# A change to a kernel

A Trainium2 kernel in Tile for eight cores. Each change is traced through the code before it is run; then its result is given, and at the end why.

## The inputs

From the reference program:

~~~python
kernel_name = 'mk_seq_preln_d1_jaxref_r4_cc7249'
~~~

The reference program's inputs, by name, type and shape, before any split over the cores:

~~~text
L0_attn_x: bfloat16 [16, 512, 256]
L0_attn_Wq: bfloat16 [256, 256]
L0_attn_bq: bfloat16 [256]
L0_attn_Wk: bfloat16 [256, 256]
L0_attn_bk: bfloat16 [256]
L0_attn_Wv: bfloat16 [256, 256]
L0_attn_bv: bfloat16 [256]
L0_attn_Wo: bfloat16 [256, 256]
L0_ffn_router_w: bfloat16 [8, 256]
L0_ffn_router_b: bfloat16 [8]
L0_ffn_temperature: bfloat16 [1]
L0_ffn_wg: bfloat16 [8, 256, 512]
L0_ffn_wp: bfloat16 [8, 256, 512]
L0_ffn_wo: bfloat16 [8, 512, 256]
~~~

## The kernel

This version passes the check below.

~~~python
from concourse import mybir
from concourse.masks import make_identity
FP = mybir.dt.float32
BF = mybir.dt.bfloat16
U32 = mybir.dt.uint32
A = mybir.ActivationFunctionType
O = mybir.AluOpType
X = mybir.AxisListType.X
def input_shard_spec():
    return {"L0_attn_x": (("core_a", "core_b", "hbm"), None, None)}
def kernel(tc, ins, outs):
    nc = tc.nc
    v, s, g_, pe = nc.vector, nc.scalar, nc.gpsimd, nc.tensor
    x = ins["L0_attn_x"]
    out = outs[0]
    ALL = [list(range(8))]
    with tc.sbuf_pool(name="const", bufs=1) as cp, tc.sbuf_pool(name="work", bufs=2) as wp_, \
            tc.psum_pool(name="psc", bufs=2) as psc, tc.psum_pool(name="pv", bufs=1) as ppv, \
            tc.psum_pool(name="pm", bufs=3) as pm:
        xs = cp.tile([128, 8, 256], BF, name="xs")
        for b in range(2):
            nc.sync.dma_start(out=xs[:, 4 * b:4 * b + 4, :], in_=x[b].rearrange("(c p) e -> p c e", p=128))
        wqk_n = {}
        for nm in ("q", "k"):
            t = cp.tile([128, 4, 256], BF, name=f"wn{nm}")
            g_.memset(t[:], 0.0)
            src = ins["L0_attn_W" + nm][:, :].rearrange("(g i d) e -> i d g e", g=4, i=4)
            for i in range(4):
                nc.sync.dma_start(out=t[32 * i:32 * i + 16, :, :], in_=src[i])
            wqk_n[nm] = t
        wv_n = cp.tile([128, 2, 256], BF, name="wvn")
        nc.sync.dma_start(out=wv_n[:], in_=ins["L0_attn_Wv"][:, :].rearrange("(c p) e -> p c e", p=128))
        wo_n = cp.tile([128, 2, 16, 16], BF, name="won")
        nc.sync.dma_start(out=wo_n[:].rearrange("p c h d -> p c (h d)"), in_=ins["L0_attn_Wo"][:, :].rearrange("(c p) e -> p c e", p=128))
        bqk = {}
        for nm in ("q", "k"):
            t = cp.tile([128, 4], BF, name=f"b{nm}")
            g_.memset(t[:], 0.0)
            src = ins["L0_attn_b" + nm][:].rearrange("(g i d) -> i d g", g=4, i=4)
            for i in range(4):
                nc.sync.dma_start(out=t[32 * i:32 * i + 16, :], in_=src[i])
            bqk[nm] = t
        bv = cp.tile([128, 256], BF, name="bv")
        nc.sync.dma_start(out=bv[:], in_=ins["L0_attn_bv"][:].partition_broadcast(128))
        rb = cp.tile([128, 8], BF, name="rb")
        nc.sync.dma_start(out=rb[:], in_=ins["L0_ffn_router_b"][:].partition_broadcast(128))
        tmp = cp.tile([128, 1], BF, name="tmp")
        nc.sync.dma_start(out=tmp[:], in_=ins["L0_ffn_temperature"][:].partition_broadcast(128))
        rw_n = cp.tile([8, 256], BF, name="rwn")
        nc.sync.dma_start(out=rw_n[:], in_=ins["L0_ffn_router_w"][:, :])
        wg = cp.tile([128, 8, 2, 512], BF, name="wg")
        wpp = cp.tile([128, 8, 2, 512], BF, name="wpp")
        wo = cp.tile([128, 8, 4, 256], BF, name="wo")
        for e in range(8):
            nc.sync.dma_start(out=wg[:, e], in_=ins["L0_ffn_wg"][e].rearrange("(c p) f -> p c f", p=128))
            nc.sync.dma_start(out=wpp[:, e], in_=ins["L0_ffn_wp"][e].rearrange("(c p) f -> p c f", p=128))
            nc.sync.dma_start(out=wo[:, e], in_=ins["L0_ffn_wo"][e].rearrange("(c p) f -> p c f", p=128))
        ident = cp.tile([128, 128], BF, name="ident")
        make_identity(nc, ident[:])
        identf = cp.tile([128, 128], FP, name="identf")
        v.tensor_copy(identf[:], ident[:])
        ones = cp.tile([128, 128], FP, name="ones")
        v.memset(ones[:], 1.0)
        epsc = cp.tile([128, 4], FP, name="epsc")
        v.memset(epsc[:], -0.5)
        io8i = cp.tile([128, 8], mybir.dt.int32, name="io8i")
        g_.iota(io8i[:], pattern=[[1, 8]], base=0, channel_multiplier=0)
        io8 = cp.tile([128, 8], FP, name="io8")
        v.tensor_copy(io8[:], io8i[:])
        invT = cp.tile([128, 1], FP, name="invT")
        v.tensor_scalar(invT[:], tmp[:], 0.1, None, O.max)
        v.reciprocal(invT[:], invT[:])
        bqkf = {}
        for nm in ("q", "k"):
            t = cp.tile([128, 4], FP, name=f"bf{nm}")
            v.tensor_copy(t[:], bqk[nm][:])
            bqkf[nm] = t
        sel4 = cp.tile([128, 4, 32], BF, name="sel4")
        v.tensor_copy(sel4[:].rearrange("p a b -> p (a b)"), ident[:])
        augq = cp.tile([128, 512], BF, name="augq")
        augk = cp.tile([128, 512], BF, name="augk")
        v.memset(augq[:], 0.0)
        v.memset(augk[:], 0.0)
        def rowsum(dst, r):
            v.tensor_reduce(dst, sel4[:, :, r:r + 1].rearrange("p a b -> p (a b)"), X, O.add)
        ind = cp.tile([128, 4], FP, name="ind")
        for r in (16, 17, 18):
            rowsum(ind[:, r - 16:r - 15], r)
        v.tensor_copy(augq[:, 0:1], ind[:, 0:1])
        v.tensor_copy(augq[:, 511:512], ind[:, 1:2])
        v.tensor_scalar(augk[:], augk[:], ind[:, 2:3], None, O.add)
        v.tensor_scalar(augk[:, 511:512], ind[:, 0:1], -4.0e9, ind[:, 2:3], O.mult, O.add)
        v.tensor_scalar(augk[:, 0:1], ind[:, 1:2], -4.0e9, ind[:, 2:3], O.mult, O.add)
        aug = {"q": augq, "k": augk}
        sel = cp.tile([128, 4], BF, name="sel")
        v.tensor_copy(sel[:], sel4[:, :, 16:17].rearrange("p a b -> p (a b)"))
        wT = {}
        for nm in ("q", "k"):
            t = cp.tile([128, 2, 4, 128], BF, name=f"wT{nm}")
            for gi in range(4):
                pt = pm.tile([128, 2, 128], BF, name="ptw", tag="mm")
                for c in range(2):
                    pe.transpose(pt[:, c, :], wqk_n[nm][:, gi, 128 * c:128 * c + 128], ident[:])
                s.copy(t[:, :, gi, :], pt[:])
            wT[nm] = t
        wvT = cp.tile([128, 2, 256], BF, name="wvT")
        for c in range(2):
            pt = pm.tile([128, 2, 128], BF, name="ptv", tag="mm")
            for f in range(2):
                pe.transpose(pt[:, f, :], wv_n[:, f, 128 * c:128 * c + 128], ident[:])
            s.copy(wvT[:, c, :], pt[:].rearrange("p a b -> p (a b)"))
        wo_p = cp.tile([128, 2, 16, 32], BF, name="wop")
        g_.memset(wo_p[:], 0.0)
        for c in range(2):
            g_.tensor_copy(wo_p[:, c, :, 0:16], wo_n[:, c])
        woT = cp.tile([128, 4, 256], BF, name="woT")
        for gi in range(4):
            pt = pm.tile([128, 2, 128], BF, name="pto", tag="mm")
            for c in range(2):
                pe.transpose(pt[:, c, :], wo_p[:, c, 4 * gi:4 * gi + 4, :].rearrange("p a b -> p (a b)"), ident[:])
            s.copy(woT[:, gi, :], pt[:].rearrange("p a b -> p (a b)"))
        rwT = cp.tile([128, 2, 8], BF, name="rwT")
        ptr = pm.tile([128, 2, 8], BF, name="ptr", tag="mm")
        for c in range(2):
            pe.transpose(ptr[:, c, :], rw_n[:, 128 * c:128 * c + 128], ident[0:8, 0:8])
        v.tensor_copy(rwT[:], ptr[:])
        def layernorm(src, dst):
            st = wp_.tile([128, 4, 6], FP, name="st")
            mv = wp_.tile([128, 4, 2], FP, name="mv")
            rs = wp_.tile([128, 4], FP, name="rs")
            for c in range(4):
                v.bn_stats(st[:, c, :], src[:, c, :])
                v.bn_aggr(mv[:, c, :], st[:, c, :])
            g_.tensor_scalar(rs[:], mv[:, :, 1:2].rearrange("p a b -> p (a b)"), 1e-5, None, O.add)
            g_.tensor_tensor(rs[:], rs[:], epsc[:], O.pow)
            for c in range(4):
                v.tensor_scalar(dst[:, c, :], src[:, c, :], mv[:, c, 0:1], rs[:, c:c + 1], O.subtract, O.mult)
        def transpose_tok(src, dst):
            for e in range(2):
                pt = pm.tile([128, 512], BF, name="ptx", tag="mm")
                for c in range(4):
                    pe.transpose(pt[:, 128 * c:128 * c + 128], src[:, c, 128 * e:128 * e + 128], ident[:])
                v.tensor_copy(dst[:, e, :], pt[:])
        qT, kT, vA = [], [], []
        for b in range(2):
            xn = wp_.tile([128, 4, 256], BF, name="xn", bufs=1)
            layernorm(xs[:, 4 * b:4 * b + 4], xn)
            xT = wp_.tile([128, 2, 512], BF, name="xT", bufs=1)
            transpose_tok(xn, xT)
            qt = cp.tile([128, 4, 512], BF, name=f"qt{b}")
            kt = cp.tile([128, 4, 512], BF, name=f"kt{b}")
            va = cp.tile([128, 4, 16, 32], BF, name=f"va{b}")
            g_.memset(va[:, :, :, 16:32], 1.0)
            for gi in range(4):
                for nm, dst in (("k", kt), ("q", qt)):
                    ps = pm.tile([128, 512], FP, name="psq", tag="mm")
                    for c in range(2):
                        pe.matmul(ps[:], wT[nm][:, c, gi, :], xT[:, c, :], start=c == 0, stop=c == 1)
                    v.scalar_tensor_tensor(dst[:, gi, :], ps[:], bqkf[nm][:, gi:gi + 1], aug[nm][:], O.add, O.add)
                if gi == 0:
                    for t in range(4):
                        ps = pm.tile([128, 256], FP, name="psv", tag="mm")
                        for c in range(2):
                            pe.matmul(ps[:], xT[:, c, 128 * t:128 * t + 128], wvT[:, c, :], start=c == 0, stop=c == 1)
                        v.tensor_tensor(va[:, t, :, 0:16], ps[:].rearrange("p (h d) -> p h d", h=16),
                                        bv[:].rearrange("p (h d) -> p h d", h=16), O.add)
            qT.append(qt)
            kT.append(kt)
            vA.append(va)
        mine = [cp.tile([128, 1024], BF, name=f"mine{b}") for b in range(2)]
        every = [cp.tile([128, 8, 1024], BF, name=f"every{b}") for b in range(2)]
        post = []
        def attention(b):
            raw = wp_.tile([128, 4, 512], BF, name="raw")
            att = wp_.tile([128, 4, 512], BF, name="att")
            for gi in range(4):
                po = ppv.tile([128, 512], FP, name="po", tag="po")
                pts = {}
                for pr in range(2):
                    for kc in range(4):
                        ps = psc.tile([128, 2, 512], FP, name="ps", tag="ps")
                        for j in range(2):
                            r = 32 * (2 * pr + j)
                            pe.matmul(ps[:, j, :], kT[b][r:r + 32, gi, 128 * kc:128 * kc + 128], qT[b][r:r + 32, gi, :],
                                      start=True, stop=True, tile_position=(r, 0))
                        p = wp_.tile([128, 2, 512], BF, name="p", bufs=8)
                        s.activation(p[:], ps[:], A.Exp, scale=0.25)
                        pts[pr, kc] = p
                for kc in range(4):
                    for i in range(4):
                        pe.matmul(po[32 * i:32 * i + 32, :], vA[b][:, kc, 4 * gi + i, :], pts[i // 2, kc][:, i % 2, :],
                                  start=kc == 0, stop=kc == 3, tile_position=(0, 32 * i))
                v.tensor_copy(raw[:, gi, :], po[:])
                psm = pm.tile([128, 4, 4], FP, name="psm", tag="mm")
                for t in range(4):
                    pe.matmul(psm[:, t, :], raw[:, gi, 128 * t:128 * t + 128], sel[:], start=True, stop=True)
                rcf = wp_.tile([128, 4, 4], FP, name="rcf")
                rc = wp_.tile([128, 16, 32], BF, name="rc")
                v.reciprocal(rcf[:], psm[:])
                g_.tensor_copy(rc[:], rcf[:].rearrange("p a b -> p (a b)").unsqueeze(2).to_broadcast([128, 16, 32]))
                pb = pm.tile([128, 512], FP, name="pb", tag="mm")
                for t in range(4):
                    pe.matmul(pb[:, 128 * t:128 * t + 128], rc[:, 4 * t:4 * t + 4, :].rearrange("p a b -> p (a b)"), ident[:],
                              start=True, stop=True)
                v.tensor_tensor(att[:, gi, :], pb[:], raw[:, gi, :], O.mult)
            return att
        def after(b, att):
            x1 = wp_.tile([128, 4, 256], FP, name="x1")
            for h in range(2):
                ps = pm.tile([128, 2, 256], FP, name="pswo", tag="mm")
                for t2 in range(2):
                    t = 2 * h + t2
                    for gi in range(4):
                        pe.matmul(ps[:, t2, :], att[:, gi, 128 * t:128 * t + 128], woT[:, gi, :], start=gi == 0, stop=gi == 3)
                v.tensor_tensor(x1[:, 2 * h:2 * h + 2, :], ps[:], xs[:, 4 * b + 2 * h:4 * b + 2 * h + 2, :], O.add)
            xn = wp_.tile([128, 4, 256], BF, name="xn2")
            layernorm(x1, xn)
            xT = wp_.tile([128, 2, 512], BF, name="x2T")
            transpose_tok(xn, xT)
            acc = wp_.tile([128, 4, 256], FP, name="acc")
            g_.tensor_tensor(acc[:], x1[:], xn[:], O.add)
            pl = pm.tile([128, 4, 8], FP, name="pl", tag="mm")
            for t in range(4):
                for c in range(2):
                    pe.matmul(pl[:, t, :], xT[:, c, 128 * t:128 * t + 128], rwT[:, c, :], start=c == 0, stop=c == 1)
            def wt(nm, shape=(128, 4, 8), dt=FP):
                return wp_.tile(list(shape), dt, name=nm)
            def b4(a):
                return a.unsqueeze(2).to_broadcast([128, 4, 8])
            def b8(a):
                return a.unsqueeze(1).to_broadcast([128, 4, 8])
            L = wt("L")
            v.tensor_tensor(L[:], pl[:], b8(rb[:]), O.add)
            rm = wt("rm", (128, 4))
            v.tensor_reduce(rm[:], L[:], X, O.max)
            v.tensor_tensor(L[:], L[:], b4(rm[:]), O.subtract)
            pt = pm.tile([32, 128], FP, name="pt32", tag="mm")
            pe.transpose(pt[:], L[:].rearrange("p a b -> p (a b)"), identf[:])
            cm = wt("cm", (32, 1))
            v.tensor_reduce(cm[:], pt[:], X, O.max)
            pt1 = pm.tile([1, 32], FP, name="pt1", tag="mm")
            pe.transpose(pt1[:], cm[:], identf[0:32, 0:32])
            cm1 = wt("cm1", (1, 8))
            v.tensor_reduce(cm1[:], pt1[:].rearrange("p (a b) -> p b a", a=4), X, O.max)
            pcm = pm.tile([128, 8], FP, name="pcm", tag="mm")
            pe.matmul(pcm[:], ones[0:1, :], cm1[:], start=True, stop=True)
            v.tensor_tensor(L[:], L[:], b8(pcm[:]), O.subtract)
            K = wt("K")
            s.activation(K[:], L[:], A.Exp, scale=invT[:])
            rs = wt("rsk", (128, 4))
            cs = wt("csk", (128, 8))
            for it in range(3):
                v.tensor_reduce(rs[:], K[:], X, O.add)
                v.reciprocal(rs[:], rs[:])
                v.tensor_tensor(K[:], K[:], b4(rs[:]), O.mult)
                pc = pm.tile([128, 4, 8], FP, name="pc", tag="mm")
                pe.matmul(pc[:].rearrange("p a b -> p (a b)"), ones[:], K[:].rearrange("p a b -> p (a b)"), start=True, stop=True)
                v.tensor_reduce(cs[:], pc[:].rearrange("p a b -> p b a"), X, O.add)
                v.reciprocal(cs[:], cs[:])
                v.tensor_tensor(K[:], K[:], b8(cs[:]), O.mult)
            v.tensor_reduce(rs[:], K[:], X, O.add)
            v.tensor_scalar(rs[:], rs[:], 1e-8, None, O.add)
            v.reciprocal(rs[:], rs[:])
            v.tensor_tensor(K[:], K[:], b4(rs[:]), O.mult)
            m8 = wt("m8")
            ix = wt("ix", dt=U32)
            for t in range(4):
                v.max(m8[:, t, :], K[:, t, :])
                v.max_index(ix[:, t, :], m8[:, t, :], K[:, t, :])
            ixf = wt("ixf", (128, 4, 2))
            v.tensor_copy(ixf[:], ix[:, :, 0:2])
            v.tensor_tensor(rs[:], m8[:, :, 0], m8[:, :, 1], O.add)
            v.tensor_scalar(rs[:], rs[:], 1e-8, None, O.add)
            v.reciprocal(rs[:], rs[:])
            o1 = wt("o1")
            o2 = wt("o2")
            v.tensor_tensor(o1[:], b8(io8[:]), b4(ixf[:, :, 0]), O.is_equal)
            v.tensor_tensor(o2[:], b8(io8[:]), b4(ixf[:, :, 1]), O.is_equal)
            v.tensor_tensor(o1[:], o1[:], o2[:], O.add)
            v.tensor_tensor(o1[:], o1[:], K[:], O.mult)
            gw = wt("gw")
            v.tensor_tensor(gw[:], o1[:], b4(rs[:]), O.mult)
            return xT, acc, gw
        def moe(b, xT, acc, gw):
            for e in range(8):
                hT = wp_.tile([128, 4, 512], BF, name="hT")
                for f in range(4):
                    pg = pm.tile([128, 512], FP, name="pg", tag="mm")
                    pp = pm.tile([128, 512], FP, name="pp", tag="mm")
                    for c in range(2):
                        pe.matmul(pg[:], wg[:, e, c, 128 * f:128 * f + 128], xT[:, c, :], start=c == 0, stop=c == 1)
                    for c in range(2):
                        pe.matmul(pp[:], wpp[:, e, c, 128 * f:128 * f + 128], xT[:, c, :], start=c == 0, stop=c == 1)
                    rg = wp_.tile([128, 512], BF, name="rg", bufs=2)
                    if b == 0:
                        v.tensor_scalar(rg[:], pg[:], 0.0, None, O.max)
                    else:
                        s.activation(rg[:], pg[:], A.Relu)
                    v.tensor_tensor(hT[:, f, :], pp[:], rg[:], O.mult)
                for h in range(2):
                    py = pm.tile([128, 2, 256], FP, name="py", tag="mm")
                    for t2 in range(2):
                        t = 2 * h + t2
                        for f in range(4):
                            pe.matmul(py[:, t2, :], hT[:, f, 128 * t:128 * t + 128], wo[:, e, f, :], start=f == 0, stop=f == 3)
                    for t2 in range(2):
                        t = 2 * h + t2
                        dst = mine[b][:].rearrange("p (t d) -> p t d", t=4)[:, t, :] if e == 7 else acc[:, t, :]
                        v.scalar_tensor_tensor(dst, py[:, t2, :], gw[:, t, e:e + 1], acc[:, t, :], O.mult, O.add)
        def send(b):
            with tc.collective(replica_groups=ALL, shared_outs=[every[b][:]], sems=1) as cc:
                (recv,) = cc.sems
                cc.remote_dma_broadcast_einops(every[b][:], mine[b][:], remote_sem=recv, repeat="R p f -> S p R f")
                cc.wait_inc(recv, 16, acquire=[every[b][:]])
            for r in range(8):
                nc.sync.dma_start(out=out[2 * r + b].rearrange("(t p) d -> p t d", p=128),
                                  in_=every[b][:, r, :].rearrange("p (t d) -> p t d", t=4))
        a0 = attention(0)
        a1 = attention(1)
        r0 = after(0, a0)
        moe(0, *r0)
        r1 = after(1, a1)
        moe(1, *r1)
        send(0)
        send(1)
~~~

## The check

Each version is built for the chip and then run in the instruction-level simulator with its race detector on. The run must end, and the outputs must be finite and agree with the reference within bounds. A version can fail by a data race, a semaphore race, a deadlock, NaN or inf, wrong values, a read of memory that it has not written, or a refusal by the build. The simulator fills memory that was never written with NaN and refuses most reads of bytes that still belong to an earlier tile. Tile gives a tile its slot at its first write; tiles of one tag take their slots in the order in which the code first writes them, while other ready work may be reordered; a deadlock over slots is found when the kernel is built.

## Change 1, to the kernel above

~~~diff
--- before.py
+++ after.py
@@ -15,23 +15,18 @@
     out = outs[0]
     ALL = [list(range(8))]
     with tc.sbuf_pool(name="const", bufs=1) as cp, tc.sbuf_pool(name="work", bufs=2) as wp_, \
-            tc.psum_pool(name="psc", bufs=2) as psc, tc.psum_pool(name="pv", bufs=1) as ppv, \
-            tc.psum_pool(name="pm", bufs=3) as pm:
+            tc.psum_pool(name="psc", bufs=3) as psc, tc.psum_pool(name="pm", bufs=2) as pm:
         xs = cp.tile([128, 8, 256], BF, name="xs")
-        for b in range(2):
+        wn = {}
+        for nm in ("k", "q"):
+            wn[nm] = cp.tile([128, 2, 256], BF, name="wn" + nm)
+        def ldx(b):
             nc.sync.dma_start(out=xs[:, 4 * b:4 * b + 4, :], in_=x[b].rearrange("(c p) e -> p c e", p=128))
-        wqk_n = {}
-        for nm in ("q", "k"):
-            t = cp.tile([128, 4, 256], BF, name=f"wn{nm}")
-            g_.memset(t[:], 0.0)
-            src = ins["L0_attn_W" + nm][:, :].rearrange("(g i d) e -> i d g e", g=4, i=4)
-            for i in range(4):
-                nc.sync.dma_start(out=t[32 * i:32 * i + 16, :, :], in_=src[i])
-            wqk_n[nm] = t
+        ldx(0)
+        for nm in ("k", "q"):
+            s.dma_start(out=wn[nm][:], in_=ins["L0_attn_W" + nm][:, :].rearrange("(c p) e -> p c e", p=128))
         wv_n = cp.tile([128, 2, 256], BF, name="wvn")
-        nc.sync.dma_start(out=wv_n[:], in_=ins["L0_attn_Wv"][:, :].rearrange("(c p) e -> p c e", p=128))
-        wo_n = cp.tile([128, 2, 16, 16], BF, name="won")
-        nc.sync.dma_start(out=wo_n[:].rearrange("p c h d -> p c (h d)"), in_=ins["L0_attn_Wo"][:, :].rearrange("(c p) e -> p c e", p=128))
+        s.dma_start(out=wv_n[:], in_=ins["L0_attn_Wv"][:, :].rearrange("(c p) e -> p c e", p=128))
         bqk = {}
         for nm in ("q", "k"):
             t = cp.tile([128, 4], BF, name=f"b{nm}")
@@ -41,13 +36,21 @@
                 nc.sync.dma_start(out=t[32 * i:32 * i + 16, :], in_=src[i])
             bqk[nm] = t
         bv = cp.tile([128, 256], BF, name="bv")
-        nc.sync.dma_start(out=bv[:], in_=ins["L0_attn_bv"][:].partition_broadcast(128))
+        s.dma_start(out=bv[:], in_=ins["L0_attn_bv"][:].partition_broadcast(128))
+        ldx(1)
+        wo_n = cp.tile([128, 2, 256], BF, name="won")
+        nc.sync.dma_start(out=wo_n[:], in_=ins["L0_attn_Wo"][:, :].rearrange("(c p) e -> p c e", p=128))
         rb = cp.tile([128, 8], BF, name="rb")
         nc.sync.dma_start(out=rb[:], in_=ins["L0_ffn_router_b"][:].partition_broadcast(128))
         tmp = cp.tile([128, 1], BF, name="tmp")
         nc.sync.dma_start(out=tmp[:], in_=ins["L0_ffn_temperature"][:].partition_broadcast(128))
         rw_n = cp.tile([8, 256], BF, name="rwn")
         nc.sync.dma_start(out=rw_n[:], in_=ins["L0_ffn_router_w"][:, :])
+        xrT = []
+        for b in range(2):
+            t = cp.tile([128, 2, 512], BF, name=f"xrT{b}")
+            nc.sync.dma_start_transpose(out=t[:], in_=x[b])
+            xrT.append(t)
         wg = cp.tile([128, 8, 2, 512], BF, name="wg")
         wpp = cp.tile([128, 8, 2, 512], BF, name="wpp")
         wo = cp.tile([128, 8, 4, 256], BF, name="wo")
@@ -57,230 +60,313 @@
             nc.sync.dma_start(out=wo[:, e], in_=ins["L0_ffn_wo"][e].rearrange("(c p) f -> p c f", p=128))
         ident = cp.tile([128, 128], BF, name="ident")
         make_identity(nc, ident[:])
-        identf = cp.tile([128, 128], FP, name="identf")
-        v.tensor_copy(identf[:], ident[:])
-        ones = cp.tile([128, 128], FP, name="ones")
-        v.memset(ones[:], 1.0)
-        epsc = cp.tile([128, 4], FP, name="epsc")
-        v.memset(epsc[:], -0.5)
-        io8i = cp.tile([128, 8], mybir.dt.int32, name="io8i")
-        g_.iota(io8i[:], pattern=[[1, 8]], base=0, channel_multiplier=0)
-        io8 = cp.tile([128, 8], FP, name="io8")
-        v.tensor_copy(io8[:], io8i[:])
-        invT = cp.tile([128, 1], FP, name="invT")
-        v.tensor_scalar(invT[:], tmp[:], 0.1, None, O.max)
-        v.reciprocal(invT[:], invT[:])
-        bqkf = {}
-        for nm in ("q", "k"):
-            t = cp.tile([128, 4], FP, name=f"bf{nm}")
-            v.tensor_copy(t[:], bqk[nm][:])
-            bqkf[nm] = t
-        sel4 = cp.tile([128, 4, 32], BF, name="sel4")
-        v.tensor_copy(sel4[:].rearrange("p a b -> p (a b)"), ident[:])
+        halfc = cp.tile([128, 4], FP, name="halfc")
+        g_.memset(halfc[:], -0.5)
+        ind = cp.tile([128, 4], FP, name="ind")
+        sel4 = ident[:].rearrange("p (a b) -> p a b", a=4)
+        for r in (16, 17, 18):
+            v.tensor_reduce(ind[:, r - 16:r - 15], sel4[:, :, r], X, O.add)
         augq = cp.tile([128, 512], BF, name="augq")
         augk = cp.tile([128, 512], BF, name="augk")
-        v.memset(augq[:], 0.0)
-        v.memset(augk[:], 0.0)
-        def rowsum(dst, r):
-            v.tensor_reduce(dst, sel4[:, :, r:r + 1].rearrange("p a b -> p (a b)"), X, O.add)
-        ind = cp.tile([128, 4], FP, name="ind")
-        for r in (16, 17, 18):
-            rowsum(ind[:, r - 16:r - 15], r)
+        g_.memset(augq[:], 0.0)
+        g_.memset(augk[:], 0.0)
         v.tensor_copy(augq[:, 0:1], ind[:, 0:1])
         v.tensor_copy(augq[:, 511:512], ind[:, 1:2])
         v.tensor_scalar(augk[:], augk[:], ind[:, 2:3], None, O.add)
         v.tensor_scalar(augk[:, 511:512], ind[:, 0:1], -4.0e9, ind[:, 2:3], O.mult, O.add)
         v.tensor_scalar(augk[:, 0:1], ind[:, 1:2], -4.0e9, ind[:, 2:3], O.mult, O.add)
         aug = {"q": augq, "k": augk}
-        sel = cp.tile([128, 4], BF, name="sel")
-        v.tensor_copy(sel[:], sel4[:, :, 16:17].rearrange("p a b -> p (a b)"))
+        bqkf = {}
+        for nm in ("q", "k"):
+            t = cp.tile([128, 4], FP, name=f"bf{nm}")
+            g_.tensor_copy(t[:], bqk[nm][:])
+            bqkf[nm] = t
+        identf = cp.tile([128, 128], FP, name="identf")
+        g_.tensor_copy(identf[:], ident[:])
+        ones = cp.tile([128, 128], FP, name="ones")
+        g_.memset(ones[:], 1.0)
+        onesb = cp.tile([128, 128], BF, name="onesb")
+        g_.memset(onesb[:], 1.0)
+        io8i = cp.tile([128, 8], mybir.dt.int32, name="io8i")
+        g_.iota(io8i[:], pattern=[[1, 8]], base=0, channel_multiplier=0)
+        io8 = cp.tile([128, 8], FP, name="io8")
+        g_.tensor_copy(io8[:], io8i[:])
+        invT = cp.tile([128, 1], FP, name="invT")
+        sumrw = cp.tile([128, 8], FP, name="sumrw")
+        rwT = cp.tile([128, 2, 8], BF, name="rwT")
+        woT = cp.tile([128, 2, 272], BF, name="woT")
+        wvT = cp.tile([128, 2, 256], BF, name="wvT")
         wT = {}
-        for nm in ("q", "k"):
-            t = cp.tile([128, 2, 4, 128], BF, name=f"wT{nm}")
-            for gi in range(4):
-                pt = pm.tile([128, 2, 128], BF, name="ptw", tag="mm")
-                for c in range(2):
-                    pe.transpose(pt[:, c, :], wqk_n[nm][:, gi, 128 * c:128 * c + 128], ident[:])
-                s.copy(t[:, :, gi, :], pt[:])
-            wT[nm] = t
-        wvT = cp.tile([128, 2, 256], BF, name="wvT")
-        for c in range(2):
-            pt = pm.tile([128, 2, 128], BF, name="ptv", tag="mm")
+        for nm in ("k", "q"):
+            wT[nm] = cp.tile([128, 2, 16, 32], BF, name="wT" + nm)
+            g_.memset(wT[nm][:], 0.0)
+        def mm(shape, dt=FP, nm="mm"):
+            return pm.tile(list(shape), dt, name=nm, tag="mm")
+        def prep_qk(nm, eng):
+            pt = mm([128, 2, 256], BF)
+            for c in range(2):
+                for f in range(2):
+                    pe.transpose(pt[:, c, 128 * f:128 * f + 128], wn[nm][:, f, 128 * c:128 * c + 128], ident[:])
+            src = pt[:].rearrange("p c (h d) -> p c h d", h=16)
+            (s.copy if eng is s else v.tensor_copy)(wT[nm][:, :, :, 0:16], src)
+        def prep_v():
+            pt = mm([128, 2, 256], BF)
+            for c in range(2):
+                for f in range(2):
+                    pe.transpose(pt[:, c, 128 * f:128 * f + 128], wv_n[:, f, 128 * c:128 * c + 128], ident[:])
+            s.copy(wvT[:], pt[:])
+        def prep_o():
+            pt = mm([128, 2, 256], BF)
+            for c in range(2):
+                for f in range(2):
+                    pe.transpose(pt[:, c, 128 * f:128 * f + 128], wo_n[:, f, 128 * c:128 * c + 128], ident[:])
+            v.tensor_copy(woT[:, :, 0:256], pt[:])
+            ptr = mm([128, 2, 8], BF)
+            for c in range(2):
+                pe.transpose(ptr[:, c, :], rw_n[:, 128 * c:128 * c + 128], ident[0:8, 0:8])
+            v.tensor_copy(rwT[:], ptr[:])
+        def prep_r():
+            pM = mm([128, 3, 8])
+            for c in range(2):
+                for f in range(2):
+                    pe.matmul(pM[:, c, :], wo_n[:, f, 128 * c:128 * c + 128], rwT[:, f, :], start=f == 0, stop=f == 1)
             for f in range(2):
-                pe.transpose(pt[:, f, :], wv_n[:, f, 128 * c:128 * c + 128], ident[:])
-            s.copy(wvT[:, c, :], pt[:].rearrange("p a b -> p (a b)"))
-        wo_p = cp.tile([128, 2, 16, 32], BF, name="wop")
-        g_.memset(wo_p[:], 0.0)
-        for c in range(2):
-            g_.tensor_copy(wo_p[:, c, :, 0:16], wo_n[:, c])
-        woT = cp.tile([128, 4, 256], BF, name="woT")
-        for gi in range(4):
-            pt = pm.tile([128, 2, 128], BF, name="pto", tag="mm")
-            for c in range(2):
-                pe.transpose(pt[:, c, :], wo_p[:, c, 4 * gi:4 * gi + 4, :].rearrange("p a b -> p (a b)"), ident[:])
-            s.copy(woT[:, gi, :], pt[:].rearrange("p a b -> p (a b)"))
-        rwT = cp.tile([128, 2, 8], BF, name="rwT")
-        ptr = pm.tile([128, 2, 8], BF, name="ptr", tag="mm")
-        for c in range(2):
-            pe.transpose(ptr[:, c, :], rw_n[:, 128 * c:128 * c + 128], ident[0:8, 0:8])
-        v.tensor_copy(rwT[:], ptr[:])
-        def layernorm(src, dst):
+                pe.matmul(pM[:, 2, :], onesb[:], rwT[:, f, :], start=f == 0, stop=f == 1)
+            mh = wp_.tile([128, 2, 8], FP, name="mh")
+            v.tensor_copy(woT[:, :, 256:264], pM[:, 0:2, :])
+            v.tensor_copy(mh[:], woT[:, :, 256:264])
+            v.tensor_tensor(woT[:, :, 264:272], pM[:, 0:2, :], mh[:], O.subtract)
+            v.tensor_copy(sumrw[:], pM[:, 2, :])
+            v.tensor_scalar(invT[:], tmp[:], 0.1, None, O.max)
+            v.reciprocal(invT[:], invT[:])
+        def lnstats(src):
             st = wp_.tile([128, 4, 6], FP, name="st")
             mv = wp_.tile([128, 4, 2], FP, name="mv")
             rs = wp_.tile([128, 4], FP, name="rs")
             for c in range(4):
                 v.bn_stats(st[:, c, :], src[:, c, :])
                 v.bn_aggr(mv[:, c, :], st[:, c, :])
-            g_.tensor_scalar(rs[:], mv[:, :, 1:2].rearrange("p a b -> p (a b)"), 1e-5, None, O.add)
-            g_.tensor_tensor(rs[:], rs[:], epsc[:], O.pow)
+            g_.tensor_scalar(rs[:], mv[:, :, 1], 1e-5, None, O.add)
+            g_.tensor_tensor(rs[:], rs[:], halfc[:], O.pow)
+            return mv, rs
+        def lnapply(src, dst, mv, rs, eng):
             for c in range(4):
-                v.tensor_scalar(dst[:, c, :], src[:, c, :], mv[:, c, 0:1], rs[:, c:c + 1], O.subtract, O.mult)
-        def transpose_tok(src, dst):
+                eng.tensor_scalar(dst[:, c, :], src[:, c, :], mv[:, c, 0:1], rs[:, c:c + 1], O.subtract, O.mult)
+        def tr_tok(src, dst, copy):
+            pt = mm([128, 2, 512], BF)
             for e in range(2):
-                pt = pm.tile([128, 512], BF, name="ptx", tag="mm")
                 for c in range(4):
-                    pe.transpose(pt[:, 128 * c:128 * c + 128], src[:, c, 128 * e:128 * e + 128], ident[:])
-                v.tensor_copy(dst[:, e, :], pt[:])
-        qT, kT, vA = [], [], []
+                    pe.transpose(pt[:, e, 128 * c:128 * c + 128], src[:, c, 128 * e:128 * e + 128], ident[:])
+            copy(dst[:], pt[:])
+        qT, kT, vA, xT1 = [], [], [], []
         for b in range(2):
+            qT.append(cp.tile([128, 4, 512], BF, name=f"qt{b}"))
+            kT.append(cp.tile([128, 4, 512], BF, name=f"kt{b}"))
+            va = cp.tile([128, 4, 16, 17], BF, name=f"va{b}")
+            g_.memset(va[:, :, :, 16:17], 1.0)
+            vA.append(va)
+            xT1.append(cp.tile([128, 2, 512], BF, name=f"xT{b}"))
+        def ln1(b, eng):
             xn = wp_.tile([128, 4, 256], BF, name="xn", bufs=1)
-            layernorm(xs[:, 4 * b:4 * b + 4], xn)
-            xT = wp_.tile([128, 2, 512], BF, name="xT", bufs=1)
-            transpose_tok(xn, xT)
-            qt = cp.tile([128, 4, 512], BF, name=f"qt{b}")
-            kt = cp.tile([128, 4, 512], BF, name=f"kt{b}")
-            va = cp.tile([128, 4, 16, 32], BF, name=f"va{b}")
-            g_.memset(va[:, :, :, 16:32], 1.0)
-            for gi in range(4):
-                for nm, dst in (("k", kt), ("q", qt)):
-                    ps = pm.tile([128, 512], FP, name="psq", tag="mm")
-                    for c in range(2):
-                        pe.matmul(ps[:], wT[nm][:, c, gi, :], xT[:, c, :], start=c == 0, stop=c == 1)
-                    v.scalar_tensor_tensor(dst[:, gi, :], ps[:], bqkf[nm][:, gi:gi + 1], aug[nm][:], O.add, O.add)
-                if gi == 0:
-                    for t in range(4):
-                        ps = pm.tile([128, 256], FP, name="psv", tag="mm")
-                        for c in range(2):
-                            pe.matmul(ps[:], xT[:, c, 128 * t:128 * t + 128], wvT[:, c, :], start=c == 0, stop=c == 1)
-                        v.tensor_tensor(va[:, t, :, 0:16], ps[:].rearrange("p (h d) -> p h d", h=16),
-                                        bv[:].rearrange("p (h d) -> p h d", h=16), O.add)
-            qT.append(qt)
-            kT.append(kt)
-            vA.append(va)
+            src = xs[:, 4 * b:4 * b + 4]
+            lnapply(src, xn, *lnstats(src), eng)
+            return xn
+        def qk(b, gi, nm):
+            dst = qT[b] if nm == "q" else kT[b]
+            ps = mm([128, 512])
+            for c in range(2):
+                pe.matmul(ps[:], wT[nm][:, c, 4 * gi:4 * gi + 4, :].rearrange("p a b -> p (a b)"), xT1[b][:, c, :], start=c == 0, stop=c == 1)
+            v.scalar_tensor_tensor(dst[:, gi, :], ps[:], bqkf[nm][:, gi:gi + 1], aug[nm][:], O.add, O.add)
+        def vproj(b, t2):
+            ps = mm([128, 2, 256])
+            for t in range(2):
+                for c in range(2):
+                    pe.matmul(ps[:, t, :], xT1[b][:, c, 128 * (2 * t2 + t):128 * (2 * t2 + t) + 128], wvT[:, c, :], start=c == 0, stop=c == 1)
+            v.tensor_tensor(vA[b][:, 2 * t2:2 * t2 + 2, :, 0:16], ps[:].rearrange("p t (h d) -> p t h d", h=16),
+                            bv[:].rearrange("p (h d) -> p h d", h=16).unsqueeze(1).to_broadcast([128, 2, 16, 16]), O.add)
         mine = [cp.tile([128, 1024], BF, name=f"mine{b}") for b in range(2)]
         every = [cp.tile([128, 8, 1024], BF, name=f"every{b}") for b in range(2)]
-        post = []
-        def attention(b):
-            raw = wp_.tile([128, 4, 512], BF, name="raw")
-            att = wp_.tile([128, 4, 512], BF, name="att")
-            for gi in range(4):
-                po = ppv.tile([128, 512], FP, name="po", tag="po")
-                pts = {}
-                for pr in range(2):
-                    for kc in range(4):
-                        ps = psc.tile([128, 2, 512], FP, name="ps", tag="ps")
-                        for j in range(2):
-                            r = 32 * (2 * pr + j)
-                            pe.matmul(ps[:, j, :], kT[b][r:r + 32, gi, 128 * kc:128 * kc + 128], qT[b][r:r + 32, gi, :],
-                                      start=True, stop=True, tile_position=(r, 0))
-                        p = wp_.tile([128, 2, 512], BF, name="p", bufs=8)
-                        s.activation(p[:], ps[:], A.Exp, scale=0.25)
-                        pts[pr, kc] = p
-                for kc in range(4):
-                    for i in range(4):
-                        pe.matmul(po[32 * i:32 * i + 32, :], vA[b][:, kc, 4 * gi + i, :], pts[i // 2, kc][:, i % 2, :],
-                                  start=kc == 0, stop=kc == 3, tile_position=(0, 32 * i))
-                v.tensor_copy(raw[:, gi, :], po[:])
-                psm = pm.tile([128, 4, 4], FP, name="psm", tag="mm")
+        rcp = cp.tile([128, 2, 4, 2, 8], FP, name="rcp")
+        attk = [cp.tile([128, 4, 256], BF, name=f"attk{b}") for b in range(2)]
+        def scores(u):
+            b, gi, kc = u
+            tiles = []
+            for pr in range(2):
+                ps = psc.tile([128, 2, 512], FP, name="ps", tag="ps")
+                tiles.append(ps)
+                for j in range(2):
+                    r = 32 * (2 * pr + j)
+                    pe.matmul(ps[:, j, :], kT[b][r:r + 32, gi, 128 * kc:128 * kc + 128], qT[b][r:r + 32, gi, :],
+                              start=True, stop=True, tile_position=(r, 0))
+            return tiles
+        def exps(tiles):
+            out_ = []
+            for ps in tiles:
+                p = wp_.tile([128, 2, 512], BF, name="p", bufs=15)
+                s.activation(p[:], ps[:], A.Exp, scale=0.25)
+                out_.append(p)
+            return out_
+        def pv(b, gi, pr, pts):
+            po = mm([128, 4, 2, 17])
+            for j in range(2):
                 for t in range(4):
-                    pe.matmul(psm[:, t, :], raw[:, gi, 128 * t:128 * t + 128], sel[:], start=True, stop=True)
-                rcf = wp_.tile([128, 4, 4], FP, name="rcf")
-                rc = wp_.tile([128, 16, 32], BF, name="rc")
-                v.reciprocal(rcf[:], psm[:])
-                g_.tensor_copy(rc[:], rcf[:].rearrange("p a b -> p (a b)").unsqueeze(2).to_broadcast([128, 16, 32]))
-                pb = pm.tile([128, 512], FP, name="pb", tag="mm")
-                for t in range(4):
-                    pe.matmul(pb[:, 128 * t:128 * t + 128], rc[:, 4 * t:4 * t + 4, :].rearrange("p a b -> p (a b)"), ident[:],
-                              start=True, stop=True)
-                v.tensor_tensor(att[:, gi, :], pb[:], raw[:, gi, :], O.mult)
-            return att
-        def after(b, att):
-            x1 = wp_.tile([128, 4, 256], FP, name="x1")
-            for h in range(2):
-                ps = pm.tile([128, 2, 256], FP, name="pswo", tag="mm")
-                for t2 in range(2):
-                    t = 2 * h + t2
-                    for gi in range(4):
-                        pe.matmul(ps[:, t2, :], att[:, gi, 128 * t:128 * t + 128], woT[:, gi, :], start=gi == 0, stop=gi == 3)
-                v.tensor_tensor(x1[:, 2 * h:2 * h + 2, :], ps[:], xs[:, 4 * b + 2 * h:4 * b + 2 * h + 2, :], O.add)
-            xn = wp_.tile([128, 4, 256], BF, name="xn2")
-            layernorm(x1, xn)
-            xT = wp_.tile([128, 2, 512], BF, name="x2T")
-            transpose_tok(xn, xT)
-            acc = wp_.tile([128, 4, 256], FP, name="acc")
-            g_.tensor_tensor(acc[:], x1[:], xn[:], O.add)
-            pl = pm.tile([128, 4, 8], FP, name="pl", tag="mm")
-            for t in range(4):
-                for c in range(2):
-                    pe.matmul(pl[:, t, :], xT[:, c, 128 * t:128 * t + 128], rwT[:, c, :], start=c == 0, stop=c == 1)
-            def wt(nm, shape=(128, 4, 8), dt=FP):
-                return wp_.tile(list(shape), dt, name=nm)
-            def b4(a):
-                return a.unsqueeze(2).to_broadcast([128, 4, 8])
-            def b8(a):
-                return a.unsqueeze(1).to_broadcast([128, 4, 8])
-            L = wt("L")
-            v.tensor_tensor(L[:], pl[:], b8(rb[:]), O.add)
-            rm = wt("rm", (128, 4))
-            v.tensor_reduce(rm[:], L[:], X, O.max)
-            v.tensor_tensor(L[:], L[:], b4(rm[:]), O.subtract)
-            pt = pm.tile([32, 128], FP, name="pt32", tag="mm")
-            pe.transpose(pt[:], L[:].rearrange("p a b -> p (a b)"), identf[:])
-            cm = wt("cm", (32, 1))
-            v.tensor_reduce(cm[:], pt[:], X, O.max)
-            pt1 = pm.tile([1, 32], FP, name="pt1", tag="mm")
-            pe.transpose(pt1[:], cm[:], identf[0:32, 0:32])
-            cm1 = wt("cm1", (1, 8))
-            v.tensor_reduce(cm1[:], pt1[:].rearrange("p (a b) -> p b a", a=4), X, O.max)
-            pcm = pm.tile([128, 8], FP, name="pcm", tag="mm")
-            pe.matmul(pcm[:], ones[0:1, :], cm1[:], start=True, stop=True)
-            v.tensor_tensor(L[:], L[:], b8(pcm[:]), O.subtract)
-            K = wt("K")
-            s.activation(K[:], L[:], A.Exp, scale=invT[:])
-            rs = wt("rsk", (128, 4))
-            cs = wt("csk", (128, 8))
-            for it in range(3):
+                    for k in range(4):
+                        pe.matmul(po[:, t, j, :], pts[k][pr][:, j, 128 * t:128 * t + 128], vA[b][:, k, 4 * gi + 2 * pr + j, :],
+                                  start=k == 0, stop=k == 3)
+            rc = rcp[:, b, gi, pr, :].rearrange("p (t i) -> p t i", t=4)
+            v.reciprocal(rc, po[:, :, :, 16])
+            h = 4 * gi + 2 * pr
+            v.tensor_tensor(attk[b][:, :, 16 * h:16 * h + 32].rearrange("p t (i d) -> p t i d", i=2), po[:, :, :, 0:16],
+                            rc.unsqueeze(3).to_broadcast([128, 4, 2, 16]), O.mult)
+        def wt(nm, shape=(128, 4, 8), dt=FP):
+            return wp_.tile(list(shape), dt, name=nm)
+        def b4(a):
+            return a.unsqueeze(2).to_broadcast([128, 4, 8])
+        def b8(a):
+            return a.unsqueeze(1).to_broadcast([128, 4, 8])
+        res = [None, None]
+        def after(b, tail):
+            ev = s.copy if tail else v.tensor_copy
+            st = {}
+            def s_att():
+                st["aT"] = wp_.tile([128, 2, 512], BF, name="aT", bufs=1)
+                tr_tok(attk[b], st["aT"], ev)
+                st["x1"] = wp_.tile([128, 4, 256], FP, name="x1")
+                st["L"] = wt("L")
+            def s_wo(t):
+                def go():
+                    ps = mm([128, 272])
+                    for c in range(2):
+                        pe.matmul(ps[:], st["aT"][:, c, 128 * t:128 * t + 128], woT[:, c, :], start=c == 0, stop=False)
+                    for c in range(2):
+                        pe.matmul(ps[:, 256:264], xrT[b][:, c, 128 * t:128 * t + 128], rwT[:, c, :], start=False, stop=c == 1)
+                    v.tensor_tensor(st["x1"][:, t, :], ps[:, 0:256], xs[:, 4 * b + t, :], O.add)
+                    v.tensor_reduce(st["L"][:, t, :], ps[:, 256:272].rearrange("p (a e) -> p e a", a=2), X, O.add)
+                return go
+            def s_ln():
+                mv, rs = lnstats(st["x1"])
+                st["xn"] = wp_.tile([128, 4, 256], BF, name="xn2")
+                L = st["L"]
+                t1 = wt("t1")
+                v.tensor_tensor(t1[:], b4(mv[:, :, 0]), b8(sumrw[:]), O.mult)
+                v.tensor_tensor(L[:], L[:], t1[:], O.subtract)
+                v.tensor_tensor(L[:], L[:], b4(rs[:]), O.mult)
+                v.tensor_tensor(L[:], L[:], b8(rb[:]), O.add)
+                rm = wt("rm", (128, 4))
+                v.tensor_reduce(rm[:], L[:], X, O.max)
+                v.tensor_tensor(L[:], L[:], b4(rm[:]), O.subtract)
+                lnapply(st["x1"], st["xn"], mv, rs, v if tail else g_)
+            def s_c1():
+                pt = mm([32, 128])
+                pe.transpose(pt[:], st["L"][:].rearrange("p a b -> p (a b)"), identf[:])
+                st["cm"] = wt("cm", (32, 1))
+                v.tensor_reduce(st["cm"][:], pt[:], X, O.max)
+            def s_c2():
+                pt1 = mm([1, 32])
+                pe.transpose(pt1[:], st["cm"][:], identf[0:32, 0:32])
+                st["cm1"] = wt("cm1", (1, 8))
+                v.tensor_reduce(st["cm1"][:], pt1[:].rearrange("p (a b) -> p b a", a=4), X, O.max)
+            def s_c3():
+                pcm = mm([128, 8])
+                pe.matmul(pcm[:], ones[0:1, :], st["cm1"][:], start=True, stop=True)
+                L = st["L"]
+                v.tensor_tensor(L[:], L[:], b8(pcm[:]), O.subtract)
+                st["K"] = wt("K")
+                s.activation(st["K"][:], L[:], A.Exp, scale=invT[:])
+                st["rs"] = wt("rsk", (128, 4))
+                st["cs"] = wt("csk", (128, 8))
+            def s_xT():
+                st["xT"] = wp_.tile([128, 2, 512], BF, name="x2T")
+                tr_tok(st["xn"], st["xT"], ev)
+                st["acc"] = wp_.tile([128, 4, 256], FP, name="acc")
+                g_.tensor_tensor(st["acc"][:], st["x1"][:], st["xn"][:], O.add)
+            def rown(eps):
+                K, rs = st["K"], st["rs"]
                 v.tensor_reduce(rs[:], K[:], X, O.add)
+                if eps:
+                    v.tensor_scalar(rs[:], rs[:], eps, None, O.add)
                 v.reciprocal(rs[:], rs[:])
                 v.tensor_tensor(K[:], K[:], b4(rs[:]), O.mult)
-                pc = pm.tile([128, 4, 8], FP, name="pc", tag="mm")
-                pe.matmul(pc[:].rearrange("p a b -> p (a b)"), ones[:], K[:].rearrange("p a b -> p (a b)"), start=True, stop=True)
-                v.tensor_reduce(cs[:], pc[:].rearrange("p a b -> p b a"), X, O.add)
-                v.reciprocal(cs[:], cs[:])
-                v.tensor_tensor(K[:], K[:], b8(cs[:]), O.mult)
-            v.tensor_reduce(rs[:], K[:], X, O.add)
-            v.tensor_scalar(rs[:], rs[:], 1e-8, None, O.add)
-            v.reciprocal(rs[:], rs[:])
-            v.tensor_tensor(K[:], K[:], b4(rs[:]), O.mult)
-            m8 = wt("m8")
-            ix = wt("ix", dt=U32)
-            for t in range(4):
-                v.max(m8[:, t, :], K[:, t, :])
-                v.max_index(ix[:, t, :], m8[:, t, :], K[:, t, :])
-            ixf = wt("ixf", (128, 4, 2))
-            v.tensor_copy(ixf[:], ix[:, :, 0:2])
-            v.tensor_tensor(rs[:], m8[:, :, 0], m8[:, :, 1], O.add)
-            v.tensor_scalar(rs[:], rs[:], 1e-8, None, O.add)
-            v.reciprocal(rs[:], rs[:])
-            o1 = wt("o1")
-            o2 = wt("o2")
-            v.tensor_tensor(o1[:], b8(io8[:]), b4(ixf[:, :, 0]), O.is_equal)
-            v.tensor_tensor(o2[:], b8(io8[:]), b4(ixf[:, :, 1]), O.is_equal)
-            v.tensor_tensor(o1[:], o1[:], o2[:], O.add)
-            v.tensor_tensor(o1[:], o1[:], K[:], O.mult)
-            gw = wt("gw")
-            v.tensor_tensor(gw[:], o1[:], b4(rs[:]), O.mult)
-            return xT, acc, gw
+            def s_it(it):
+                def go():
+                    K, cs = st["K"], st["cs"]
+                    rown(None)
+                    pc = mm([128, 4, 8])
+                    pe.matmul(pc[:].rearrange("p a b -> p (a b)"), ones[:], K[:].rearrange("p a b -> p (a b)"), start=True, stop=True)
+                    v.tensor_reduce(cs[:], pc[:].rearrange("p a b -> p b a"), X, O.add)
+                    v.reciprocal(cs[:], cs[:])
+                    v.tensor_tensor(K[:], K[:], b8(cs[:]), O.mult)
+                return go
+            def s_top():
+                K, rs = st["K"], st["rs"]
+                rown(1e-8)
+                m8 = wt("m8")
+                ix = wt("ix", dt=U32)
+                for t in range(4):
+                    v.max(m8[:, t, :], K[:, t, :])
+                    v.max_index(ix[:, t, :], m8[:, t, :], K[:, t, :])
+                ixf = wt("ixf", (128, 4, 2))
+                v.tensor_copy(ixf[:], ix[:, :, 0:2])
+                v.tensor_tensor(rs[:], m8[:, :, 0], m8[:, :, 1], O.add)
+                v.tensor_scalar(rs[:], rs[:], 1e-8, None, O.add)
+                v.reciprocal(rs[:], rs[:])
+                o1 = wt("o1")
+                o2 = wt("o2")
+                v.tensor_tensor(o1[:], b8(io8[:]), b4(ixf[:, :, 0]), O.is_equal)
+                v.tensor_tensor(o2[:], b8(io8[:]), b4(ixf[:, :, 1]), O.is_equal)
+                v.tensor_tensor(o1[:], o1[:], o2[:], O.add)
+                v.tensor_tensor(o1[:], o1[:], K[:], O.mult)
+                gw = wt("gw")
+                v.tensor_tensor(gw[:], o1[:], b4(rs[:]), O.mult)
+                res[b] = (st["xT"], st["acc"], gw)
+            return [s_att] + [s_wo(t) for t in range(4)] + [s_ln, s_c1, s_c2, s_c3, s_xT] + [s_it(i) for i in range(3)] + [s_top]
+        xn = ln1(0, v)
+        prep_qk("k", s)
+        prep_qk("q", s)
+        tr_tok(xn, xT1[0], v.tensor_copy)
+        qk(0, 0, "k")
+        qk(0, 0, "q")
+        units = [(b, gi, kc) for b in range(2) for gi in range(4) for kc in range(4)]
+        bg = {}
+        def at(n, f):
+            bg.setdefault(n, []).append(f)
+        at(0, prep_v)
+        at(0, lambda: vproj(0, 0))
+        at(1, lambda: vproj(0, 1))
+        for gi in (1, 2, 3):
+            at(4 * gi - 3, lambda gi=gi: qk(0, gi, "k"))
+            at(4 * gi - 2, lambda gi=gi: qk(0, gi, "q"))
+        xnb = []
+        at(0, lambda: xnb.append(ln1(1, g_)))
+        at(6, lambda: tr_tok(xnb[0], xT1[1], v.tensor_copy))
+        at(7, prep_o)
+        at(8, prep_r)
+        at(10, lambda: vproj(1, 0))
+        at(11, lambda: vproj(1, 1))
+        at(11, lambda: qk(1, 0, "k"))
+        at(12, lambda: qk(1, 0, "q"))
+        for gi in (1, 2, 3):
+            at(4 * gi + 9, lambda gi=gi: qk(1, gi, "k"))
+            at(4 * gi + 10, lambda gi=gi: qk(1, gi, "q"))
+        for n, f in enumerate(after(0, False)):
+            at(18 + n, f)
+        EN = {mybir.EngineType.PE, mybir.EngineType.Activation}
+        with tc.manual_schedule(engines=EN):
+            pend = scores(units[0])
+            pts = {}
+            for n, u in enumerate(units):
+                nxt = scores(units[n + 1]) if n + 1 < len(units) else None
+                pts.setdefault(n // 4, []).append(exps(pend))
+                if n >= 4 and n % 4 < 2:
+                    m = n // 4 - 1
+                    pv(m // 4, m % 4, n % 4, pts[m])
+                for f in bg.get(n, []):
+                    f()
+                pend = nxt
+            for pr in range(2):
+                pv(1, 3, pr, pts[7])
+            for f in after(1, True):
+                f()
         def moe(b, xT, acc, gw):
             for e in range(8):
                 hT = wp_.tile([128, 4, 512], BF, name="hT")
@@ -315,11 +401,7 @@
             for r in range(8):
                 nc.sync.dma_start(out=out[2 * r + b].rearrange("(t p) d -> p t d", p=128),
                                   in_=every[b][:, r, :].rearrange("p (t d) -> p t d", t=4))
-        a0 = attention(0)
-        a1 = attention(1)
-        r0 = after(0, a0)
-        moe(0, *r0)
-        r1 = after(1, a1)
-        moe(1, *r1)
+        for b in range(2):
+            moe(b, *res[b])
         send(0)
         send(1)
~~~

### Trace

1. The diff in order:
 - Pools: `psc` 2→3, `ppv` dropped, `pm` 3→2.
 - Loads: Wq, Wk, Wv and bv move to the scalar queue and load unpadded; `xrT` is new, by `dma_start_transpose`.
 - Constants: `sel4` becomes a view of `ident`, and several memsets and copies move to gpsimd. New: `onesb`, `sumrw`, a 272-wide `woT`, and a zeroed `wT` `[128,2,16,32]`.
 - `prep_*` functions, `lnstats`/`lnapply`, `tr_tok`, and `qk`/`vproj` as callable pieces.
 - `va` rows of 17; `rcp`, `attk`; `scores`/`exps`/`pv` with `p` bufs=15.
 - `after` becomes 14 stages, with logits computed from the Wo matmul.
 - A 32-unit loop with a background table under `manual_schedule` for PE and Activation.
 - `moe` reads `res[b]`.

2. PSUM space. `ps` is 2×512×4 = 4096 B, two banks, so three slots take 6. The largest `mm` tile is 2048 B (`[128,2,512]` BF, `[128,512]` FP), so two slots take 2. The total is 8 of 8 banks. It fits exactly.

3. SBUF space, const, in bytes per partition padded to 32:
 - xs 4096, wn 2048, wvn 1024, bqk 64, bv 512, won 1024, rb+tmp 64, rwn 512, xrT 4096: 13440.
 - wg, wpp, wo 49152: 62592.
 - ident 256, halfc+ind 64, aug 2048, bqkf 64, identf+ones+onesb 1280, io8i+io8+invT+sumrw 128, rwT 32: 66464.
 - woT 1088, wvT 1024, wT 4096, qt/kt 16384, va 4352, xT 4096: 97504.
 - mine 4096, every 32768, rcp 512, attk 4096: 138976.

4. Work: xn 2048, p 30720, aT 2048, x1 8192, xn2 4096, x2T 4096, acc 8192, hT 8192, rg 2048 give 69632. The small tiles (mh, st, mv, rs, L, t1, rm, cm, cm1, K, rsk, csk, m8, ix, ixf, o1, o2, gw) give 2880. Total 211488. The Trainium skill's SBUF page leaves about 208 KiB after the descriptor scratch, about 212,800, so about 1,300 B remain. One more `p` buffer would not fit; fifteen does.

5. Does `ps` deadlock? `scores(units[0])` writes tiles 0 and 1. At n=0 `scores(units[1])` writes tile 2 in slot 3, and tile 3 needs the slot of tile 0, whose reader `exps(pend)` is traced afterwards. That reader is on Activation and needs only tile 0, so it can run while PE waits. At n=26, tile 55 needs tile 52, the first exp of unit 26; on Activation that precedes the later `s.activation(st["K"][:]...)`. No cycle appears.

6. Does `p` run out? Unit n writes tiles 2n and 2n+1. At n=4m+4, group m holds 8 and the new unit 2, so 10 are live before `pv(...,0)`. At n=4m+5, 4 of group m and 4 new ones remain. In strict rotation tile 2n+1 needs tile 2n−14, of unit n−7; for n−7=4m' its reader runs at n=4m'+4, and n is 4m'+7. Fifteen suffice.

7. `mm` with two slots: every stage writes at most one tile, or two in sequence (`prep_o`), and each has a reader on vector or scalar depending on nothing later on PE. `prep_v` copies with `s.copy` after `exps` of unit 0, which is already satisfiable. In `moe`, pg and pp take both slots and both are released by the relu and the multiply. No deadlock follows.

8. Are background products ready in time? qk(0,1) runs at n=1,2; `scores` of unit 4 is issued at n=3. qk(0,3) at 9,10 precedes n=11. `tr_tok` for b=1 is at 6; vproj(1,·) at 10,11; qk(1,0) at 11,12 before n=15; qk(1,3) at 21,22 before n=27. pv(0,3) is at 16,17 and `after(0)` starts at 18; its 14 stages end at 31, the last unit. prep_o and prep_r at 7 and 8 precede all users of `woT`, `rwT`, `invT` and `sumrw`. pv(1,3) follows the loop, then `after(1)`. Both `res` entries are set before `moe`.

9. Never-written bytes? `wT` is zeroed, then `[:, :, :, 0:16]` filled, so rows 16..31 of each head block project to zero; `bqkf` comes from zeroed `bqk`. `va` column 16 is memset and 0:16 written by `vproj`. `woT` 0:256 comes from prep_o, 256:264 and 264:272 from prep_r. `rcp` is written over all eight values before its read. `attk` gets columns 16h..16h+31 for h=0,2,..,14, all 256. Every read has a writer.

10. `pv`: stationary `[keys, 128 queries]`, moving `[keys, 17]`, output `[128,17]` in one bank (544 B). Eight (t, j) groups run one after another, k innermost. A `start` clears the bits of the whole bank, but the PSUM page states that data stays, and finished groups receive no further add. Column 16 is the sum of exponentials, dividing columns 0:16. Head `4*gi + 2*pr + j` matches the layout of Wo's input columns.

11. `s_wo`: the first matmul starts over 272 columns, c=1 accumulates, then two matmuls add `xrT`·`rwT` into 256:264 with `start=False`. Their bits are set by the first one, so they add. No matmul with `stop=True` writes the columns outside that slice; on hardware, the skill states, `last_mm` has no observable effect, and the read is ordered after the matmuls by Tile.

12. Logits: high and low parts of Wo·rw are summed by `"p (a e) -> p e a"`, the x part joins the high columns, and mean×`sumrw` is subtracted before the product with `rs` and `rb` is added. This equals the layernorm followed by the router. `onesb` against `rwT` gives the row sums on all partitions. M in `prep_r` contracts over Wo's output, with `rwT[:, f, :]` on the same axis. It is at least as precise as logits from bf16 `xn`.

13. `dma_start_transpose(out=t[:], in_=x[b])`: `xs` loads x on the sync queue as BF without a cast, so x is 2-byte; 512 rows is a multiple of 16, the destination is SBUF and the issuer HWDGE. Both transposes share one stream, so the corruption of two streams does not arise, and Tile keeps transposes apart from remote sends. The `[256,512]` result into `[128,2,512]` needs feature 128c+p at (p, c); the element order for a 3-D output is not printed.

14. Engine legality: gpsimd takes only SBUF operands here (`lnstats` on `mv`, `rs` and `halfc`, `lnapply` on `xs` or `x1`, `acc`, constants). `pv`'s vector ops take one PSUM input each. Row tiles in `scores` put j=0 and j=1 in different banks.

15. Weighing: nothing printed yields a race, deadlock or unwritten read. The riskiest new accesses are the transposed load, then the tight SBUF sum, closed by `bufs=15` with about 1,300 B spare. The partial accumulation into `ps[:, 256:264]` is closed by the preceding `start=c == 0` matmul over all of `ps`. The forecast is a pass.

Verdict before the run: it passes the check (chance of passing: 77 in 100).

### Result

The version passed the check.

## Why change 1 passed

A near version deadlocked:

~~~text
concourse.bass_interp.DeadlockException: Deadlock detected!
Tile p_374 (needed by I-375, InstActivation from kernel.py::206) is waiting for a slot of tag 'p' (without tag= or offset=, a tile's tag is its name) of pool 'work' (bufs=8); all of that tag's slots are held by p_290, p_292, p_330, p_332, p_350, p_352, p_364, p_366.
Tile ps_371 (needed by I-372, InstMatmult from kernel.py::199) is waiting for a slot of tag 'ps' (without tag= or offset=, a tile's tag is its name) of pool 'psc' (bufs=3); all of that tag's slots are held by ps_358, ps_361, ps_368.
If the tiles on a line above must be live at the same time, raise bufs= for their tag or give some of them another tag.
[cut]
~~~

From that version to this one (the hunks that bear on the fault; 2 others are left out):

~~~diff
--- before.py
+++ after.py
@@ -203,26 +203,20 @@
             out_ = []
             for ps in tiles:
-                p = wp_.tile([128, 2, 512], BF, name="p", bufs=8)
+                p = wp_.tile([128, 2, 512], BF, name="p", bufs=15)
                 s.activation(p[:], ps[:], A.Exp, scale=0.25)
                 out_.append(p)
             return out_
-        pvt = {}
-        def pv(u, ptiles):
-            b, gi, kc = u
-            pvt.setdefault((b, gi), []).append(ptiles)
-            if kc < 3:
-                return
-            po = mm([128, 4, 4, 17])
-            for k in range(4):
-                for pr in range(2):
-                    for j in range(2):
-                        i = 2 * pr + j
-                        for t in range(4):
-                            pe.matmul(po[:, t, i, :], pvt[b, gi][k][pr][:, j, 128 * t:128 * t + 128], vA[b][:, k, 4 * gi + i, :],
-                                      start=k == 0, stop=k == 3)
-            rc = rcp[:, b, gi, :].rearrange("p (t i) -> p t i", t=4)
+        def pv(b, gi, pr, pts):
+            po = mm([128, 4, 2, 17])
+            for j in range(2):
+                for t in range(4):
+                    for k in range(4):
+                        pe.matmul(po[:, t, j, :], pts[k][pr][:, j, 128 * t:128 * t + 128], vA[b][:, k, 4 * gi + 2 * pr + j, :],
+                                  start=k == 0, stop=k == 3)
+            rc = rcp[:, b, gi, pr, :].rearrange("p (t i) -> p t i", t=4)
             v.reciprocal(rc, po[:, :, :, 16])
-            v.tensor_tensor(attk[b][:, :, 64 * gi:64 * gi + 64].rearrange("p t (i d) -> p t i d", i=4), po[:, :, :, 0:16],
-                            rc.unsqueeze(3).to_broadcast([128, 4, 4, 16]), O.mult)
+            h = 4 * gi + 2 * pr
+            v.tensor_tensor(attk[b][:, :, 16 * h:16 * h + 32].rearrange("p t (i d) -> p t i d", i=2), po[:, :, :, 0:16],
+                            rc.unsqueeze(3).to_broadcast([128, 4, 2, 16]), O.mult)
         def wt(nm, shape=(128, 4, 8), dt=FP):
             return wp_.tile(list(shape), dt, name=nm)
@@ -360,15 +354,16 @@
         with tc.manual_schedule(engines=EN):
             pend = scores(units[0])
-            prev = None
+            pts = {}
             for n, u in enumerate(units):
                 nxt = scores(units[n + 1]) if n + 1 < len(units) else None
-                pt = exps(pend)
+                pts.setdefault(n // 4, []).append(exps(pend))
+                if n >= 4 and n % 4 < 2:
+                    m = n // 4 - 1
+                    pv(m // 4, m % 4, n % 4, pts[m])
                 for f in bg.get(n, []):
                     f()
-                if prev is not None:
-                    pv(*prev)
-                prev = (u, pt)
                 pend = nxt
-            pv(*prev)
+            for pr in range(2):
+                pv(1, 3, pr, pts[7])
             for f in after(1, True):
                 f()
~~~

The place most likely to break is the loop that ties `p`, `ps` and PE order together under `manual_schedule(engines=EN)`.

Near version: `p` had `bufs=8`, and a group's `pv` (`if kc < 3: return`) came after the next unit's `exps` and after `scores` of the unit beyond. The message shows all eight `p` slots held; the first `pv` that reads them comes after unit 4's `exps`, so they belong to units 0 to 3. `p_374`, the ninth, is unit 4's first exp and waits for them. `ps_371`, unit 5's second tile, waits for a slot that exp would release. The `pv` that frees `p` stands behind `ps_371`'s matmul on PE, so the ring closes.

Passing version: the order `scores`, `exps`, `pv` remains, but `bufs=15` covers the need. In program order 8 of group m plus 2 new give 10 live before `pv(...,0)`, which then frees 4. With `aT` at `bufs=1`, 2048 B, the sums of steps 3 and 4 leave about 1,300 B.

The rule, from the message and the code: a tile needs a free slot, and a slot's releasing reader must not stand behind a waiter on it, directly or, as here, through a wait on another tag.

The same lines held a second fault, not run past the build: k outermost with `start=k==0` for 16 groups in one bank. By the PSUM page each start clears the bank's bits, so 15 groups would lose their k=0 sums. Now k is innermost.

On a chip. No chip run of this version is shown, and a pass in the simulator leaves that open.

The trace in hindsight. Step 6 decided it: 10 live `p` tiles in program order against 15; in the strict rotation that it supposes, 2n+1−15 = 2n−14, whose reader has been issued. The general case n−7 = 4m'+k holds too, since n = 4m'+7+k is past 4m'+4. Steps 5 and 6 treat `ps` and `p` apart; the joint ring through PE order, the one the near version hit, is not written out, and step 15 does not list it among the riskiest. Step 10 closes the bank-clearing hazard by noting "k innermost". The sums of steps 3 and 4 recount to 138976, 69632, 2880 and 211488. Step 13 left the transposed element order open as not printed; the result settles it for the simulator.

To carry over. When a software-pipelined loop under a fixed engine order delays the last reader of a group of tiles, count the tiles live up to that reader, including those that earlier work on its engine indirectly requires, and compare with `bufs`. When several accumulation groups share a PSUM bank and quadrant and each begins with its own `start`, check that each group finishes before the next one's start.
